# A change to a kernel

A Trainium2 kernel in raw Bass. Each change is traced through the code before it is run; then its result is given, and at the end why.

## The inputs

From the reference program:

~~~python
kernel_name = 'mk_xattn_ffn_d4_seqx_r8_039bb1'
~~~

The reference program's inputs, by name, type and shape:

~~~text
x: float32 [32, 128, 128]
ctx_768: float32 [32, 77, 96]
mask_BxS2_bk0: bool [32, 77]
L0_xattn_q_w: float32 [128, 128]
L0_xattn_q_b: float32 [128]
L0_xattn_kv_w: float32 [96, 256]
L0_xattn_kv_b: float32 [256]
L0_xattn_proj_w: float32 [128, 128]
L0_xattn_proj_b: float32 [128]
L0_ffn_gamma: float32 [128]
L0_ffn_beta: float32 [128]
L0_ffn_Wg: float32 [8, 128]
L0_ffn_bg: float32 [8]
L0_ffn_W1: float32 [8, 512, 128]
L0_ffn_b1: float32 [8, 512]
L0_ffn_W2: float32 [8, 128, 512]
L0_ffn_b2: float32 [8, 128]
L1_xattn_Wq: float32 [128, 1024]
L1_xattn_Wk: float32 [96, 1024]
L1_xattn_Wv: float32 [96, 1024]
L1_xattn_Wo: float32 [1024, 128]
L1_xattn_bo: float32 [128]
L1_ffn_Wg: float32 [128, 24]
L1_ffn_W1: float32 [24, 128, 512]
L1_ffn_b1: float32 [24, 512]
L1_ffn_W2: float32 [24, 512, 128]
L1_ffn_b2: float32 [24, 128]
L1_ffn_ln_hid_w: float32 [4, 512]
L1_ffn_ln_hid_b: float32 [4, 512]
L1_ffn_ln_out_w: float32 [128]
L1_ffn_ln_out_b: float32 [128]
L2_xattn_ln_x_g: float32 [96]
L2_xattn_ln_x_b: float32 [96]
L2_xattn_ln_l_g: float32 [128]
L2_xattn_ln_l_b: float32 [128]
L2_xattn_qn_g: float32 [64]
L2_xattn_kn_g: float32 [64]
L2_xattn_Wq: float32 [128, 128]
L2_xattn_Wkv: float32 [256, 96]
L2_xattn_Wlkv: float32 [256, 128]
L2_xattn_Wo: float32 [128, 128]
L2_xattn_bo: float32 [128]
L2_ffn_router_w: float32 [8, 128]
L2_ffn_w1: float32 [8, 128, 512]
L2_ffn_w2: float32 [8, 512, 128]
L3_xattn_Wq: float32 [128, 512]
L3_xattn_Wk: float32 [96, 512]
L3_xattn_Wv: float32 [96, 512]
L3_xattn_Wo: float32 [512, 128]
L3_xattn_bo: float32 [128]
L3_ffn_Wq: float32 [128, 128]
L3_ffn_bq: float32 [128]
L3_ffn_Wk: float32 [128, 128]
L3_ffn_bk: float32 [128]
L3_ffn_Wv: float32 [128, 128]
L3_ffn_bv: float32 [128]
L3_ffn_Wo: float32 [128, 128]
L3_ffn_bo: float32 [128]
L3_ffn_gW: float32 [128, 8]
L3_ffn_gb: float32 [8]
L3_ffn_W1: float32 [8, 128, 256]
L3_ffn_b1: float32 [8, 256]
L3_ffn_W2: float32 [8, 256, 128]
L3_ffn_b2: float32 [8, 128]
L3_ffn_ln1_g: float32 [128]
L3_ffn_ln1_b: float32 [128]
L3_ffn_ln2_g: float32 [128]
L3_ffn_ln2_b: float32 [128]
~~~

## The kernel

This version passes the check below. Parts that the changes do not touch are left out, as marked.

~~~python
from contextlib import ExitStack
import numpy as np
import concourse.bass as bass
from concourse import mybir
F32 = mybir.dt.float32
U8 = mybir.dt.uint8
U32 = mybir.dt.uint32
ALU = mybir.AluOpType
ACT = mybir.ActivationFunctionType
AX_X = mybir.AxisListType.X
P = 128
NBATCH = 32
NTURN = NBATCH // 4
NKEY = 77
# ... lines 15 to 25 left out
class Net:
# ... lines 27 to 29 left out
    def sb(self, name, shape, dt=F32):
        return self.ctx.enter_context(self.nc.sbuf_tensor(name, shape, dt))
# ... lines 32 to 42 left out
def wide_attention_stage(nc, net, spec, w, pre, kept, ready, early, post=None):
    name, heads, hd = spec["name"], spec["heads"], 64
    scale = float(hd) ** -0.5
    inner, NK, U = heads * hd, NKEY, 8
    NC, HU = inner // P, heads // U
    NU, TU = NBATCH * HU, 4 * HU
    VAR = HU
    singly = HU > 1
    with ExitStack() as ctx:
        def sb(n, shape, dt=F32):
            return ctx.enter_context(nc.sbuf_tensor(f"{name}_{n}", shape, dt))
# ... lines 54 to 56 left out
        score_ps = net.psum[:, 0:2, :]
        turn_bank, out_bank, proj_bank, prep_bank = net.banks[2:4], net.banks[4], net.banks[5], net.banks[6:8]
# ... lines 59 to 65 left out
        keys = [early.keys, sb("keys1", [P, heads, 4, NK])]
        vals = [early.vals, sb("vals1", [NK, 4, inner])]
        soft = [sb(f"soft{i}", [P, U, NK]) for i in range(4)]
        mx = [sb(f"mx{i}", [P, U]) for i in range(2)]
# ... lines 70 to 86 left out
        job_ps, keys_out, act_out = sem("job_ps"), sem("keys_out"), sem("act_out")
        scores_ready, max_ready, shifted = sem("scores_ready"), sem("max_ready"), sem("shifted")
        exp_done, sum_ready, inv_ready, probs_ready = sem("exp_done"), sem("sum_ready"), sem("inv_ready"), sem("probs_ready")
        turned, turned_out, values_done = sem("turned"), sem("turned_out"), sem("values_done")
# ... lines 91 to 125 left out
        TAIL = 10 if post else 3
        order = [job for n in range(NU + TAIL) for place in range(3) for job in jobs_at(n, place)]
        number = {job: k for k, job in enumerate(order)}
        def outs_by(job):
            some = [kind(j) in ("k", "l") for j in order[:number[job] + 1]]
            return sum(some), len(some) - sum(some)
        first_bank = [turn_bank[0], turn_bank[1], out_bank, proj_bank]
        S = 2
# ... lines 134 to 249 left out
        def maximum(dve, n):
            ps = score_ps[:, :, 0:4 * NK].rearrange("p r (j k) -> p r j k", j=4)
            dve.wait_ge(scores_ready, n + 1)
            dve.tensor_reduce(mx[n % 2][:, :].rearrange("p (r j) -> p r j", r=2), ps, AX_X, ALU.max).then_inc(max_ready, 1)
        def shift(dve, n):
            ps = score_ps[:, :, 0:4 * NK].rearrange("p r (j k) -> p r j k", j=4)
# ... lines 256 to 270 left out
        def take_others(act, t, j):
# ... lines 272 to 279 left out
            if what == "x":
                act.copy(xT[t % 2][:, :], bank[:, :]).then_inc(act_out, 1)
                return
            if not flat:
# ... lines 284 to 286 left out
                act.copy(vals[t % 2][:, b, 512 * c:512 * c + 512], bank[0:NK, :]).then_inc(act_out, 1)
# ... lines 288 to 292 left out
            act.copy(staged[i % S][0:m, :], bank[0:m, :]).then_inc(act_out, 1)
        def exponents(act, n):
            flat = soft[n % 4][:, :, :].rearrange("p h k -> p (h k)")
            act.wait_ge(shifted, n + 1)
# ... lines 297 to 300 left out
        def take_turned(act, n, i):
            act.wait_ge(turned, 2 * n + i + 1)
            act.copy(probsT[n % 2][:, 4 * i:4 * i + 4, :],
                     turn_bank[i][0:NK, :].rearrange("p (m t) -> p m t", m=4)).then_inc(turned_out, 1)
        def take_attention(act, n):
            act.wait_ge(values_done, n + 1)
            act.copy(attnT[n % 2][:, :, :], out_bank[:, :].rearrange("p (c t) -> p c t", c=4)).then_inc(attnT_ready, 1)
# ... lines 308 to 310 left out
        def add_bias(pool, t):
            after_normalize(pool, t)
            to = x[:, 4 * t:4 * t + 4, :]
            pool.tensor_tensor(to, to, bo[:, :].unsqueeze(1).to_broadcast([P, 4, P]), ALU.add).then_inc(biased, 1)
# ... lines 315 to 329 left out
        def do_job(pe, t, j):
            what, k = kind((t, j)), number[(t, j)]
            if k >= 2:
                by_dve, by_act = outs_by(order[k - 2])
                pe.wait_ge(keys_out, by_dve) if kind(order[k - 2]) in ("k", "l") else pe.wait_ge(act_out, by_act)
# ... lines 335 to 341 left out
            if what == "l":
                pe.wait_ge(act_out, outs_by((t, "t"))[1])
# ... lines 344 to 363 left out
        def scores(pe, n):
            g, u = n // HU, n % HU
            t, b = g // 4, g % 4
            pe.wait_ge(shifted, n)
            if t == 0 and u == 0:
                pe.wait_ge(first_tokens, b + 1)
            if t and b == 0:
                if t < ready:
                    pe.wait_ge(fetched[t % 2], 32 * HU * ((t + 1) // 2))
                by_dve, by_act = outs_by((t, tokens_at[t] if t < ready else scores_after[t]))
                pe.wait_ge(keys_out, by_dve)
                pe.wait_ge(act_out, by_act)
# ... lines 376 to 379 left out
        def turn_unit(pe, n, i):
# ... lines 381 to 384 left out
            if n:
                pe.wait_ge(turned_out, 2 * n + i - 1)
# ... lines 387 to 389 left out
        def values(pe, n):
            g, u = n // HU, n % HU
            t, b = g // 4, g % 4
            pe.wait_ge(turned_out, 2 * n + 2)
# ... lines 394 to 396 left out
            if b == 0 and u == 0 and t >= ready and not flat:
                pe.wait_ge(act_out, outs_by((t, len(in_turn) - 1))[1])
# ... lines 399 to 417 left out
        def _(sp):
            def fetch(t):
                if t >= 2:
                    sp.wait_ge(values_done, (t - 1) * TU)
                for u in range(HU):
                    sp.dma_start(keys[t % 2][:, U * u:U * u + U, :, :], kept["keys"][t, u, :, :, :, :]).then_inc(fetched[t % 2], 16)
# ... lines 424 to 430 left out
            for t in range(ready, NTURN if flat else ready):
                for j, (what, job) in enumerate(jobs_of[t]):
# ... lines 433 to 436 left out
                    sp.wait_ge(act_out, outs_by((t, j))[1])
# ... lines 438 to 479 left out
        def _(dve):
            picks = [Link(dve, pick_chain, t, 12) for t in range(NTURN)] if post else None
            for i in range(NC // 4 if ready < NTURN else 0):
                for odd in range(2):
                    dve.wait_ge(products_ps, NC // 4)
                    dve.tensor_copy(a[:, 8 * i + odd:8 * i + 8:2, :],
                                    net.banks[2 * i + odd][0:CTX, :].rearrange("p (h d) -> p h d", h=4)).then_inc(a_ready, 1)
# ... lines 487 to 558 left out
        def _(pe):
            for i in range(NC // 4 if ready < NTURN else 0):
                for c in range(4):
                    for odd in range(2):
                        rows = slice(64 * odd, 64 * odd + 64)
# ... lines 564 to 594 left out
def packed_attention_stage(nc, net, spec, w, later=None, first=None, behind=None):
    name, kind = spec["name"], spec["kind"]
    heads, hd = 16, 8
    scale = float(hd) ** -0.5
    own = kind == "self"
    NK, KD = (P, P) if own else (NKEY, CTX)
    with ExitStack() as ctx:
        def sb(n, shape, dt=F32):
            return ctx.enter_context(nc.sbuf_tensor(f"{name}_{n}", shape, dt))
# ... lines 604 to 608 left out
        score_ps = net.psum[:, 0:4, :]
        turn_bank, out_bank, prep_bank = net.banks[4:6], net.banks[6], net.banks[7]
# ... lines 611 to 615 left out
        qT = [sb(f"qT{i}", [P, 4 * P]) for i in range(2)]
        kbd = [sb(f"kbd{i}", [P, 4, 4, NK]) for i in range(2)]
        vals = [sb(f"vals{i}", [NK, 4, heads, 32]) for i in range(2)]
        soft = [sb(f"soft{i}", [P, heads, NK]) for i in range(4)]
        mx = [sb(f"mx{i}", [P, heads]) for i in range(2)]
# ... lines 621 to 631 left out
        scores_ready, max_ready, shifted = sem("scores_ready"), sem("max_ready"), sem("shifted")
# ... lines 633 to 637 left out
        turned, turned_out, values_done = sem("turned"), sem("turned_out"), sem("values_done")
# ... lines 639 to 657 left out
        def shift(dve, g):
            ps = score_ps[:, :, 0:4 * NK].rearrange("p r (j k) -> p r j k", j=4)
            dve.wait_ge(scores_ready, g + 1)
            dve.tensor_reduce(mx[g % 2][:, :].rearrange("p (r j) -> p r j", r=4), ps, AX_X, ALU.max).then_inc(max_ready, 1)
            dve.wait_ge(max_ready, g + 1)
            top = mx[g % 2][:, :].rearrange("p (r j) -> p r j", r=4).unsqueeze(3).to_broadcast([P, 4, 4, NK])
            dve.tensor_tensor(soft[g % 4][:, :, :].rearrange("p (r j) k -> p r j k", r=4), ps, top,
                              ALU.subtract).then_inc(shifted, 1)
        def row_sums(dve, g):
# ... lines 667 to 669 left out
            dve.tensor_reduce(rsum[g % 2][:, :], soft[g % 4][:, :, :], AX_X, ALU.add).then_inc(sum_ready, 1)
            dve.wait_ge(sum_ready, g + 1)
            dve.reciprocal(rinv[g % 2][:, :], rsum[g % 2][:, :]).then_inc(inv_ready, 1)
        def divide(dve, g):
            dve.wait_ge(values_done, g + 1)
            dve.reciprocal(recip[:, :], out_bank[:, 2 * P:3 * P]).then_inc(recip_ready, 1)
            dve.wait_ge(recip_ready, g + 1)
            dve.tensor_tensor(attnT[:, :], out_bank[:, 0:P], recip[:, :], ALU.mult).then_inc(attnT_ready, 1)
        def add(dve, g):
# ... lines 679 to 681 left out
            dve.tensor_tensor(dst[:, g, :], inp, out_bank[:, P:2 * P], ALU.add).then_inc(added, 1)
        def take_tokens(act, t):
            act.wait_ge(xT_ps, t + 1)
            act.copy(xT[:, :], prep_bank[:, :]).then_inc(xT_out, 1)
# ... lines 686 to 693 left out
        def take_queries(act, t):
            act.wait_ge(q_ps, t + 1)
            act.activation(qT[t % 2][:, :], prep_bank[:, :], ACT.Identity, bias=bq[:, 0:1]).then_inc(q_out, 1)
        def take_values(act, t):
            act.wait_ge(v_ps, t + 1)
            ps = prep_bank[0:NK, :].rearrange("p (b r j d) -> p b r j d", b=4, r=4, j=4)
# ... lines 700 to 703 left out
        def exponents(act, g):
            flat = soft[g % 4][:, :, :].rearrange("p h k -> p (h k)")
            act.wait_ge(shifted, g + 1)
            act.activation(flat, flat, ACT.Exp, scale=scale).then_inc(exp_done, 1)
        def take_turned(act, g, u):
            act.wait_ge(turned, g * 4 + u + 1)
            act.copy(probsT[g % 2][:, 4 * u:4 * u + 4, :],
                     turn_bank[u % 2][0:NK, :].rearrange("p (m t) -> p m t", m=4)).then_inc(turned_out, 1)
        def take_attention(act, g):
            act.wait_ge(values_done, g + 1)
            act.activation(attnT[:, :], out_bank[:, 0:P], ACT.Identity, bias=bv[:, 0:1]).then_inc(attnT_ready, 1)
# ... lines 715 to 717 left out
        def add_bias(pool, t):
# ... lines 719 to 724 left out
            pool.tensor_tensor(to, to, bo[:, :].unsqueeze(1).to_broadcast([P, 4, P]), ALU.add).then_inc(biased, 1)
# ... lines 726 to 742 left out
        def queries_job(pe, t):
            pe.wait_ge(k_out, t + 1)
            pe.matmul(prep_bank[:, :], wq[:, :], xT[:, :], start=True, stop=True).then_inc(q_ps, 1)
# ... lines 746 to 751 left out
        def scores(pe, g):
            t, b = g // 4, g % 4
            pe.wait_ge(shifted, g)
# ... lines 755 to 757 left out
            for r in range(4):
                rows = slice(32 * r, 32 * r + 32)
# ... lines 760 to 762 left out
        def turn_unit(pe, g, u):
            if u == 0:
                pe.wait_ge(exp_done if own else probs_ready, g + 1)
            if g or u >= 2:
                pe.wait_ge(turned_out, g * 4 + u - 1)
            for i in range(4):
                last = pe.transpose(turn_bank[u % 2][0:NK, i * P:(i + 1) * P], soft[g % 4][:, u * 4 + i, :], ident[:, :])
            last.then_inc(turned, 1)
        def values(pe, g):
            t, b = g // 4, g % 4
            pe.wait_ge(turned_out, g * 4 + 4)
# ... lines 774 to 779 left out
            for i in range(4):
                for u in range(4):
                    last = pe.matmul(out_bank[32 * u:32 * u + 32, 0:P], vals[t % 2][:, b, 4 * u + i, :],
                                     probsT[g % 2][:, 4 * u + i, :], start=(i == 0), stop=(i == 3))
            if own:
                for i in range(4):
                    for u in range(4):
                        last = pe.matmul(out_bank[32 * u:32 * u + 32, 2 * P:3 * P], ones[:, i, :],
                                         probsT[g % 2][:, 4 * u + i, :], start=(i == 0), stop=(i == 3))
            last.then_inc(values_done, 1)
        def value_bias(pe):
            pe.matmul(out_bank[:, P:2 * P], bv[:, 0:1].to_broadcast([P, P]), wo[:, 0, :], start=True,
                      stop=True).then_inc(bias_ps, 1)
        def project(pe, g):
            pe.wait_ge(attnT_ready, g + 1)
            pe.matmul(out_bank[:, P:2 * P], attnT[:, :], wo[:, 0, :], start=True, stop=True).then_inc(proj_done, 1)
# ... lines 796 to 844 left out
        def _(dve):
# ... lines 846 to 849 left out
            if own:
                dve.wait_ge(bias_ps, 1)
                dve.tensor_tensor(bo[:, :], bo[:, :], out_bank[:, P:2 * P], ALU.add).then_inc(bias_ready, 1)
# ... lines 853 to 916 left out
        def _(pe):
            if first:
                pe.wait_ge(first_loaded, 16 * len(first["loads"]))
            if own:
                value_bias(pe)
                warm_up(net, pe, turn_bank[0], 3)
            tokens_job(pe, 0)
            keys_job(pe, 0)
            if own:
                warm_up(net, pe, turn_bank[0], 2)
            queries_job(pe, 0)
            if own:
                warm_up(net, pe, turn_bank[0], 1)
# ... lines 930 to 964 left out
class Early:
    PIECES = 4
    def __init__(self, nc, net, ctx, name, heads, kept):
        self.keys = ctx.enter_context(nc.sbuf_tensor(f"{name}_keys0", [P, heads, 4, NKEY], F32))
        self.vals = ctx.enter_context(nc.sbuf_tensor(f"{name}_vals0", [NKEY, 4, 64 * heads], F32))
        self.net, self.name, self.kept, self.units = net, name, kept, heads // 8
# ... lines 971 to 973 left out
    def fetch(self, sp, k):
        u, i = divmod(k, self.PIECES)
        h = 8 * u + 2 * i
        sp.dma_start(self.keys[:, h:h + 2, :, :], self.kept["keys"][0, u, :, 2 * i:2 * i + 2, :, :]).then_inc(self.fetched, 16)
# ... lines 978 to 980 left out
class Latent:
    def __init__(self, nc, net, ctx, t):
        def sb(n, shape, dt=F32):
            return ctx.enter_context(nc.sbuf_tensor(f"L2_{n}", shape, dt))
        self.keys = sb("keys", [P, NBATCH, NKEY + P])
        self.values = sb("values", [NKEY, NBATCH, P])
        self.mask_row = sb("mask_row", [1, NBATCH, NKEY])
# ... lines 988 to 998 left out
class ContextKeys:
    def __init__(self, nc, net, ctx, latent, t):
        def sb(n, shape, dt=F32):
            return ctx.enter_context(nc.sbuf_tensor(f"L2c_{n}", shape, dt))
        def sem(n):
            return net.sem(f"L2c_{n}")
        self.net, self.latent, self.t = net, latent, t
        self.turn_bank, self.pair_bank = net.banks[6], net.banks[7]
# ... lines 1007 to 1014 left out
        self.turned, self.turned_out, self.pair_ready, self.v_out, self.k_out, self.squared = (
            sem(n) for n in ("turned", "turned_out", "pair_ready", "v_out", "k_out", "squared"))
# ... lines 1017 to 1022 left out
    def sp(self, sp):
        sp.dma_start(self.tok[:, :, :], self.t["ctx_tok"]).then_inc(self.loaded, 16)
        sp.dma_start(self.mask8[:, :], self.t["mask"]).then_inc(self.loaded, 16)
        for dst_ap, src in self.latent.loads:
# ... lines 1027 to 1029 left out
    def wait_weights(self, eng):
        eng.wait_ge(self.weights_loaded, 16 * len(self.latent.loads))
    def dve(self, dve, e):
        latent = self.latent
        if e == 0:
            dve.wait_ge(self.loaded, 32)
            dve.tensor_scalar(latent.mask_row[:, :, :], self.mask8[:, :].rearrange("p (b t) -> p b t", t=NKEY),
# ... lines 1037 to 1060 left out
        if j is not None:
            for i, bank in enumerate((self.pair_bank, self.turn_bank)):
# ... lines 1063 to 1066 left out
        if j is not None:
            dve.wait_ge(self.squared, 2 * j + 2)
            dve.tensor_reduce(self.length[j % 4][:, :], self.sq[j % 2][:, :, :].rearrange("p b (g d) -> p (b g) d", d=64),
                              AX_X, ALU.add).then_inc(self.summed, 1)
        j = self.at(e, 6)
        if j is not None:
# ... lines 1073 to 1075 left out
            dve.tensor_tensor(tokens, tokens, latent.offset[:, :].unsqueeze(1).to_broadcast([P, 4, P]), ALU.add)
        j = self.at(e, 7)
        if j is not None:
# ... lines 1079 to 1083 left out
            dve.tensor_tensor(k, k, length[:, :].unsqueeze(2).to_broadcast([NKEY, 8, 64]), ALU.mult).then_inc(self.scaled, 1)
        j = self.at(e, 9)
        if j is not None:
            dve.wait_ge(self.kT_ready, j + 1)
            dve.tensor_scalar(latent.keys[:, 4 * j:4 * j + 4, 0:NKEY],
                              self.pair_bank[:, 0:4 * NKEY].rearrange("p (b k) -> p b k", b=4),
                              latent.gq[:, 0:1], latent.gk[:, 0:1], ALU.mult, ALU.mult).then_inc(self.kT_out, 1)
    def act(self, act, e):
        latent = self.latent
# ... lines 1093 to 1103 left out
        if j is not None:
# ... lines 1105 to 1107 left out
            act.activation(self.cT[j % 2][:, :, :], self.turn_bank[0:CTX, 0:4 * NKEY].rearrange("p (b k) -> p b k", b=4),
                           ACT.Identity, scale=latent.ctx_g[:, 0:1], bias=latent.ctx_b[:, 0:1]).then_inc(self.turned_out, 1)
        j = self.at(e, 4)
        if j is not None:
            if j >= 2:
                act.wait_ge(self.summed, j - 1)
            for i, bank in enumerate((self.pair_bank, self.turn_bank)):
                ps = bank[0:NKEY, :].rearrange("p (b f) -> p b f", b=2)
                act.wait_ge(self.pair_ready, 2 * j + i + 1)
                act.copy(latent.values[:, 4 * j + 2 * i:4 * j + 2 * i + 2, :], ps[:, :, P:2 * P]).then_inc(self.v_out, 1)
                act.activation(self.sq[j % 2][:, 2 * i:2 * i + 2, :], ps[:, :, 0:P], ACT.Square).then_inc(self.squared, 1)
    def pe(self, pe, e):
        net, latent = self.net, self.latent
        j = self.at(e, 3)
        if j is not None:
            pe.wait_ge(self.normed, j + 1)
            self.taken(pe, 2 * j)
            for b in range(4):
                last = pe.transpose(self.turn_bank[0:CTX, b * NKEY:(b + 1) * NKEY], self.tok[:, 4 * j + b, :],
# ... lines 1127 to 1129 left out
        if j is not None:
            if j == 0:
                self.wait_weights(pe)
            pe.wait_ge(self.turned_out, j + 1)
            if j >= 3:
                pe.wait_ge(self.kT_out, j - 2)
            for i, bank in enumerate((self.pair_bank, self.turn_bank)):
                for b in range(2):
                    last = pe.matmul(bank[0:NKEY, 2 * P * b:2 * P * (b + 1)], self.cT[j % 2][:, 2 * i + b, :], latent.wkv[:, :],
# ... lines 1139 to 1154 left out
            pe.wait_ge(self.squared, pairs)
def latent_stage(nc, net, latent, before, behind):
    heads, NK, R = 2, NKEY + P, 4
    with ExitStack() as ctx:
        def sb(n, shape, dt=F32):
            return ctx.enter_context(nc.sbuf_tensor(f"L2x_{n}", shape, dt))
        def sem(n):
# ... lines 1162 to 1169 stand in the diff
        idle = sb("idle", [P, 1])
        xn = [sb(f"xn{i}", [P, 4, P]) for i in range(2)]; xT = sb("xT", [P, 4 * P])
        raw = [sb(f"raw{i}", [P, 4, 3 * P]) for i in range(R)]; sq = sb("sq", [P, 4, 2 * P])
        length = [sb(f"length{i}", [P, 4, 4]) for i in range(2)]; kn = sb("kn", [P, 4, P])
        qT = [sb(f"qT{i}", [P, 4 * P]) for i in range(2)]
        soft = [sb(f"soft{i}", [P, heads, NK]) for i in range(4)]
        mx, rsum, rinv = ([sb(f"{n}{i}", [P, heads]) for i in range(2)] for n in ("mx", "rsum", "rinv"))
# ... lines 1177 to 1179 left out
        E, wg = behind["E"], latent.wg
# ... lines 1181 to 1187 left out
        job_ps, keys_out, act_out = sem("job_ps"), sem("keys_out"), sem("act_out")
        squared, summed, length_ready, chain3, scaled = (
            sem(n) for n in ("squared", "summed", "length_ready", "chain3", "scaled"))
        scores_ready, max_ready, shifted = sem("scores_ready"), sem("max_ready"), sem("shifted")
        exp_done, inv_ready, probs_ready = sem("exp_done"), sem("inv_ready"), sem("probs_ready")
        turned, turned_out, values_done = sem("turned"), sem("turned_out"), sem("values_done")
# ... lines 1194 to 1204 left out
        HEAD, TAIL = -12, 7
        order = [job for n in range(HEAD, NBATCH + TAIL) for place in range(3) for job in jobs_at(n, place)]
        number = {job: k for k, job in enumerate(order)}
        def by_dve(job):
            return job[1] in ("k", "l")
        def outs_by(job):
            some = [by_dve(j) for j in order[:number[job] + 1]]
            return sum(some), len(some) - sum(some)
# ... lines 1213 to 1236 left out
        def gain(dve, t):
            for b in range(4):
                last = dve.scalar_tensor_tensor(y[:, b, :], y[:, b, :], ymean_var[:, b, 0:1], latent.gain[:, :],
# ... lines 1240 to 1273 left out
        def sum_squares(dve, t):
            tile = length[t % 2]
            dve.wait_ge(squared, t + 1)
            dve.tensor_reduce(tile[:, :, :].rearrange("p b g -> p (b g)"),
                              sq[:, :, :].rearrange("p b (g d) -> p (b g) d", d=64), AX_X, ALU.add).then_inc(chain3, 1)
# ... lines 1279 to 1281 left out
        def scale_keys(dve, t):
# ... lines 1283 to 1285 left out
            dve.tensor_tensor(kn[:, :, :].rearrange("p b (h d) -> p b h d", h=2),
                              raw[t % R][:, :, P:2 * P].rearrange("p b (h d) -> p b h d", h=2),
                              length[t % 2][:, :, 2:4].unsqueeze(3).to_broadcast([P, 4, 2, 64]), ALU.mult).then_inc(scaled, 1)
        def take_job(dve, job):
            if not by_dve(job):
                return
            t, what = job
            k = number[job]
# ... lines 1294 to 1302 stand in the diff
            for b in range(4):
                last = dve.bn_stats(stats2[:, b, :], x[:, 4 * t + b, :])
            link(last)
            dve.memset(idle[:, :], 0.0)
            for b in range(4):
                last = dve.bn_aggr(mean_var2[:, b, :], stats2[:, b, :])
            link(last)
            dve.tensor_scalar(rstd2[:, :], mean_var2[:, :, 1], EPS, None, ALU.add).then_inc(var2_ready, 1)
        def done_normalize(dve, t):
            dve.wait_ge(rstd2_ready, t + 1)
            for b in range(4):
                last = dve.tensor_scalar(behind["routed"].xn[:, 4 * t + b, :], x[:, 4 * t + b, :], mean_var2[:, b, 0:1],
                                         rstd2[:, b:b + 1], ALU.subtract, ALU.mult)
# ... lines 1316 to 1325 stand in the diff
            if n >= 2:
                dve.wait_ge(probs_ready, n - 1)
            dve.reciprocal(rinv[n % 2][:, :], rsum[n % 2][:, :]).then_inc(inv_ready, 1)
        def add(dve, g):
            dve.wait_ge(proj_done, g + 1)
            dve.wait_ge(biased, g // 4 + 1)
            dve.tensor_tensor(x[:, g, :], x[:, g, :], proj_bank[:, 0:P], ALU.add).then_inc(added, 1)
        def take_others(act, job):
            if by_dve(job):
# ... lines 1335 to 1341 stand in the diff
            elif what == "x":
                act.activation(xT[:, :], bank[:, :], ACT.Identity, scale=latent.lat_g[:, 0:1],
                               bias=latent.lat_b[:, 0:1]).then_inc(act_out, 1)
            elif what == "q":
                act.copy(qT[t % 2][:, :], bank[:, :]).then_inc(act_out, 1)
            else:
                b = int(what[1])
                if t >= R and b == 0:
                    act.wait_ge(values_done, 4 * (t - R + 1))
                act.copy(raw[t % R][:, b, :], bank[:, 0:3 * P]).then_inc(act_out, 1)
                if b == 3:
                    act.wait_ge(act_out, outs_by(job)[1])
                    act.wait_ge(summed, t)
                    act.activation(sq[:, :, :], raw[t % R][:, :, 0:2 * P], ACT.Square).then_inc(squared, 1)
        def exponents(act, n):
            t, b = n // 4, n % 4
            act.wait_ge(shifted, n + 1)
            for i in range(heads):
                tile = soft[n % 4][:, i, :]
# ... lines 1361 to 1365 left out
                if n == at:
                    act.wait_ge(made, 1)
                    act.activation(tile, tile, ACT.Sqrt).then_inc(done, 1)
        def weigh(act, n):
            act.wait_ge(inv_ready, n + 1)
            for i in range(heads):
                tile = soft[n % 4][:, i, :]
                last = act.activation(tile, tile, ACT.Copy, scale=rinv[n % 2][:, i:i + 1])
# ... lines 1374 to 1380 stand in the diff
            act.wait_ge(values_done, n + 1)
            act.copy(attnT[n % 2][:, :], out_bank[:, 0:P]).then_inc(attnT_ready, 1)
        def gather(pool, g):
            t, b = g // 4, g % 4
            if t >= 2 and b == 0:
                pool.wait_ge(combined, 2 * (t - 1))
            for k in range(2):
                pool.indirect_dma_start(got[t % 2][k][:, b, :], None, before["rows"][:, :],
# ... lines 1389 to 1400 left out
        def add_bias(pool, t):
            pool.wait_ge(normed, t + 1)
            to = x[:, 4 * t:4 * t + 4, :]
            pool.tensor_tensor(to, to, latent.bo[:, :].unsqueeze(1).to_broadcast([P, 4, P]), ALU.add).then_inc(biased, 1)
        def invert_done(pool, t):
            pool.wait_ge(var2_ready, t + 1)
            pool.tensor_tensor(rstd2[:, :], rstd2[:, :], net.minus_half[:, 0:4], ALU.pow).then_inc(rstd2_ready, 1)
# ... lines 1408 to 1417 stand in the diff
                    last = pe.transpose(bank[:, b * P:(b + 1) * P], behind["routed"].xn[:, 4 * t + b, :], ident[:, :])
            elif what == "l":
                pe.wait_ge(act_out, outs_by((t, "t"))[1])
                for b in range(4):
                    last = pe.matmul(bank[:, b * E:(b + 1) * E], lT[:, b * P:(b + 1) * P], wg[:, :], start=True, stop=True)
            elif what == "x":
                pe.wait_ge(normed, t + 1)
# ... lines 1425 to 1430 left out
                for b in range(4):
                    last = pe.transpose(bank[:, b * P:(b + 1) * P], kn[:, b, :], ident[:, :])
            else:
                b = int(what[1])
                if b == 0:
                    pe.wait_ge(act_out, outs_by((t, "x"))[1])
                last = pe.matmul(bank[:, 0:3 * P], xT[:, b * P:(b + 1) * P], wqkv[:, :], start=True, stop=True)
# ... lines 1438 to 1458 stand in the diff
            last.then_inc(turned, 1)
        def values(pe, n):
            t, b = n // 4, n % 4
            pe.wait_ge(turned_out, n + 1)
            pe.wait_ge(attnT_ready, n)
            for i in range(heads):
                out = out_bank[64 * i:64 * i + 64, 0:P]
                pe.matmul(out, latent.values[:, n, 64 * i:64 * i + 64], probs_ctx[n % 2][:, i, :], start=True, stop=False)
# ... lines 1467 to 1469 left out
        def project(pe, n):
            pe.wait_ge(attnT_ready, n + 1)
            pe.wait_ge(added, n)
            pe.matmul(proj_bank[:, 0:P], attnT[n % 2][:, :], latent.wo[:, :], start=True, stop=True).then_inc(proj_done, 1)
        def keep_warm(pe):
            pe.matmul(out_bank[:, P:4 * P], ident[:, :], ident[:, :].unsqueeze(1).to_broadcast([P, 3, P]), start=True, stop=True)
# ... lines 1476 to 1564 left out
def best(dve, link, net, scores, n, experts, top, hot, least):
    shape = [P, n, experts]
    index = net.index64[:, 0:experts].unsqueeze(1).to_broadcast(shape)
    link(dve.tensor_reduce(top, scores, AX_X, ALU.max))
    link(dve.tensor_tensor(hot, scores, top.unsqueeze(2).to_broadcast(shape), ALU.is_equal))
    link(dve.tensor_tensor(hot, hot, index, ALU.mult))
    link(dve.tensor_reduce(least, hot, AX_X, ALU.min))
    link(dve.tensor_tensor(hot, index, least.unsqueeze(2).to_broadcast(shape), ALU.is_equal))
# ... lines 1573 to 1577 left out
class Final:
    def __init__(self, nc, ctx, t):
        def sb(n, shape):
            return ctx.enter_context(nc.sbuf_tensor(f"L3f_{n}", shape, F32))
# ... lines 1582 to 1611 left out
def final_moe_stage(nc, net, final, out_dram, ctx):
    E, FC = 8, 2
    NU = NTURN * E
    parts = [(0, 1), (1, 2), (2, 4), (4, 8)]
    part_of = [next(q for q, (lo, hi) in enumerate(parts) if lo <= e < hi) for e in range(E)]
    def sb(n, shape, dt=F32):
        return ctx.enter_context(nc.sbuf_tensor(f"L3f_{n}", shape, dt))
# ... lines 1619 to 1621 left out
    hid_bank, y_bank, turn_bank, gate_bank = net.banks[0:4], net.banks[4:6], net.banks[6], net.banks[7]
# ... lines 1623 to 1664 left out
    def choose(dve, t, link):
# ... lines 1666 to 1668 left out
        link(dve.tensor_tensor(logits[:, :, :], gate_bank[:, 0:4 * E].rearrange("p (b e) -> p b e", b=4),
                               bg[:, :].unsqueeze(1).to_broadcast([P, 4, E]), ALU.add))
        top_two(dve, link, net, logits[:, :, :], 4, E, tiles)
        dve.tensor_tensor(expd[:, :, :], logits[:, :, :], tiles["top"][0].unsqueeze(2).to_broadcast([P, 4, E]),
                          ALU.subtract).then_inc(less_top, 1)
    def make_gates(dve, t, link):
        link(dve.tensor_tensor(both[:, :, :], tiles["hot"][0], tiles["hot"][1], ALU.add))
        dve.wait_ge(exp_done, t + 1)
        link(dve.tensor_reduce(small["total"][:, :], expd[:, :, :], AX_X, ALU.add))
        link(dve.reciprocal(small["share"][:, :], small["total"][:, :]))
        link(dve.tensor_tensor(expd[:, :, :], expd[:, :, :],
                               small["share"][:, :].unsqueeze(2).to_broadcast([P, 4, E]), ALU.mult))
# ... lines 1681 to 1685 left out
    def make_base(pool, t):
# ... lines 1687 to 1690 left out
        pool.tensor_tensor(to, xn[t % 2][:, :, :], g1[:, :].unsqueeze(1).to_broadcast(shape), ALU.mult).then_inc(scaled, 1)
        pool.wait_ge(scaled, t + 1)
        pool.tensor_tensor(to, to, be1[:, :].unsqueeze(1).to_broadcast(shape), ALU.add).then_inc(based, 1)
    def take_tokens(act, t):
# ... lines 1695 to 1697 left out
        act.activation(xT[t % 2][:, :], (turn_bank if t else gate_bank)[:, :], ACT.Identity, scale=g_col[:, 0:1],
# ... lines 1699 to 1708 left out
    def turn_tokens(pe, t):
# ... lines 1710 to 1714 left out
        bank = turn_bank if t else gate_bank
# ... lines 1716 to 1741 left out
    def run(ctx):
        def sb(n, shape, dt=F32):
            return ctx.enter_context(nc.sbuf_tensor(f"L3f_{n}", shape, dt))
# ... lines 1745 to 1756 left out
        def add_back(dve, t):
            dve.wait_ge(back_ps, t + 1)
            dve.wait_ge(based, t + 1)
            dve.tensor_tensor(acc[:, :, :], turn_bank[:, :].rearrange("p (b f) -> p b f", b=4), base[t % 3][:, :, :],
# ... lines 1761 to 1783 left out
        def finish(pool, t):
            shape = [P, 4, P]
            pool.wait_ge(out_normed, t + 1)
            pool.tensor_tensor(out_n[:, :, :], out_n[:, :, :], g2[:, :].unsqueeze(1).to_broadcast(shape),
                               ALU.mult).then_inc(out_scaled, 1)
            pool.wait_ge(out_scaled, t + 1)
            pool.tensor_tensor(out_n[:, :, :], out_n[:, :, :], be2[:, :].unsqueeze(1).to_broadcast(shape),
# ... lines 1791 to 1829 left out
        def turn_back(pe, t):
            pe.wait_ge(yT_ready, t + 1)
            pe.wait_ge(xT_ready, min(t + 3, NTURN))
            for b in range(4):
                last = pe.transpose(turn_bank[:, b * P:(b + 1) * P], yT[:, b * P:(b + 1) * P], ident[:, :])
# ... lines 1835 to 1929 left out
class Routed:
    def __init__(self, nc, ctx, name, tiles, xn=None, wide=0):
        def sb(n, shape, dt=F32):
            return ctx.enter_context(nc.sbuf_tensor(f"{name}_{n}", shape, dt))
# ... lines 1934 to 1942 left out
class Chosen:
    def __init__(self, nc, ctx, name, experts):
        def sb(n, shape):
            return ctx.enter_context(nc.sbuf_tensor(f"{name}_{n}", shape, F32))
# ... lines 1947 to 1949 left out
class KeysAhead:
    def __init__(self, nc, net, ctx, name, w, heads, kept, banks, pieces, sets=2):
        def sb(n, shape, dt=F32):
            return ctx.enter_context(nc.sbuf_tensor(f"{name}_{n}", shape, dt))
        def sem(n):
            return net.sem(f"{name}_{n}")
        self.net, self.w, self.kept, self.banks, self.pieces = net, w, kept, banks, pieces
        self.rounds, self.sets = heads // 8, sets
        self.a = sb("a", [CTX, heads, P])
        self.keys = [sb(f"keys{i}", [P, 8, 4, NKEY]) for i in range(sets)]
# ... lines 1960 to 1962 left out
    def pe_products(self, pe):
        for i in range(self.rounds):
            if i:
                pe.wait_ge(self.a_out, 2 * i)
            for c in range(4):
                for odd in range(2):
                    rows = slice(64 * odd, 64 * odd + 64)
# ... lines 1970 to 1972 left out
    def act_products(self, act):
        for i in range(self.rounds):
            act.wait_ge(self.products_ps, i + 1)
            for odd in range(2):
                act.copy(self.a[:, 8 * i + odd:8 * i + 8:2, :],
                         self.banks[odd][0:CTX, :].rearrange("p (h d) -> p h d", h=4)).then_inc(self.a_out, 1)
# ... lines 1979 to 2006 left out
    def sp_piece(self, sp, k):
        t, u = self.pieces[k]
        sp.wait_ge(self.out, 12 * (k + 1))
        sp.dma_start(self.kept["keys"][t, u, :, :, :, :], self.keys[k % self.sets][:, :, :, :]).then_inc(self.stored[k % self.sets], 16)
# ... lines 2011 to 2014 left out
def route(nc, net, name, E, capacity, routed, logits, beside=None, first=0, lead=0, chosen=None):
    grouped, wide = capacity is not None, routed.wide
    whole_sum = grouped or wide
    with ExitStack() as ctx:
        def sb(n, shape, dt=F32):
            return ctx.enter_context(nc.sbuf_tensor(f"{name}r_{n}", shape, dt))
# ... lines 2021 to 2037 left out
        H, CHUNKS = routed.tiles, 4
# ... lines 2039 to 2055 left out
        banks = [net.banks[2 * r:2 * r + 2] if grouped else [net.banks[0]] for r in range(len(sets))]
# ... lines 2057 to 2192 left out
        def _(pool):
# ... lines 2194 to 2196 left out
            if grouped:
                for q in range(4):
                    rows = slice(32 * q, 32 * q + 32)
# ... lines 2200 to 2239 left out
def chunk_experts(nc, net, w1_dram, w2_dram, routed, rows_dram, early):
    E, FC, N = 8, 4, 4
    with ExitStack() as ctx:
        def sb(n, shape, dt=F32):
            return ctx.enter_context(nc.sbuf_tensor(f"L2e_{n}", shape, dt))
# ... lines 2245 to 2247 left out
        rows = [sb(f"rows{i}", [P, 4, P]) for i in range(N)]; xT = [sb(f"xT{i}", [P, 4 * P]) for i in range(2)]
        hT = [sb(f"hT{i}", [P, FC, 4 * P]) for i in range(2)]; y = [sb(f"y{i}", [P, 4, P]) for i in range(2)]
        hid_bank, y_bank, turn_bank = net.banks[0:4], net.banks[4:6], net.banks[6:8]
# ... lines 2251 to 2278 left out
        def _(pool):
            for h in range(2 * E):
                if h >= N:
                    pool.wait_ge(xT_ps, h - N + 1)
                for q in range(4):
                    gather_tile(pool, net, routed, 4 * h + q, rows[h % N][:, q, :]).then_inc(gathered[h % N], 16)
# ... lines 2285 to 2297 left out
        def _(dve):
            def take_turned(h):
                dve.wait_ge(xT_ps, h + 1)
                dve.tensor_copy(xT[h % 2][:, :], turn_bank[h % 2][:, :]).then_inc(xT_ready, 1)
# ... lines 2302 to 2349 left out
def norm_and_logits(nc, net, t, routed, logits):
    E = 8
    with ExitStack() as ctx:
        def sb(n, shape, dt=F32):
            return ctx.enter_context(nc.sbuf_tensor(f"L0n_{n}", shape, dt))
# ... lines 2355 to 2362 left out
        turn_bank, gate_bank = net.banks[0:2], net.banks[2:4]
        loaded, chain, var_ready, rstd_ready, scaled, normed = (
            sem(n) for n in ("loaded", "chain", "var_ready", "rstd_ready", "scaled", "normed"))
        turned, turned_out, logits_ps, logits_out, grown = (
# ... lines 2367 to 2458 left out
def gated_experts(nc, net, w1_dram, w2_dram, gain, routed, rows_dram, early):
    FC, Q, N, R = 4, 2, 6, 4
    T = TILES_0
    with ExitStack() as ctx:
        def sb(n, shape, dt=F32):
            return ctx.enter_context(nc.sbuf_tensor(f"L0e_{n}", shape, dt))
# ... lines 2465 to 2468 left out
        rows = [sb(f"rows{i}", [P, Q, P]) for i in range(N)]; xT = [sb(f"xT{i}", [P, Q * P]) for i in range(2)]
        hT = [sb(f"hT{i}", [P, FC, Q * P]) for i in range(2)]; y = [sb(f"y{i}", [P, Q, P]) for i in range(R)]
        hid_bank, y_bank, turn_bank = net.banks[0:4], net.banks[4:6], net.banks[6:8]
# ... lines 2472 to 2474 left out
        turned, turned_out, hid_ready, hid_out, y_ready, y_out = (
# ... lines 2476 to 2571 left out
def hidden_experts(nc, net, w1_dram, b1_dram, routed, rows_dram, latent, t):
    E, FF, Q, N, H = 24, 512, 3, 4, 4
    with ExitStack() as ctx:
        def sb(n, shape, dt=F32):
            return ctx.enter_context(nc.sbuf_tensor(f"L1h_{n}", shape, dt))
# ... lines 2577 to 2579 left out
        rows = [sb(f"rows{i}", [P, Q, P]) for i in range(N)]; xT = [sb(f"xT{i}", [P, Q * P]) for i in range(2)]
        hid = [sb(f"hid{i}", [P, Q, FF]) for i in range(N)]
        hid_bank, turn_bank = net.banks[0:H], net.banks[4:6]
# ... lines 2583 to 2655 left out
def mix_hidden(nc, net, gain_dram, offset_dram, routed, rows_dram, mixed_dram, beside):
    FF, G, M, W = 512, 7, 6, 4
    NP = NBATCH // 2
    with ExitStack() as ctx:
        def sb(n, shape, dt=F32):
            return ctx.enter_context(nc.sbuf_tensor(f"L1m_{n}", shape, dt))
# ... lines 2662 to 2778 left out
def output_experts(nc, net, w2_dram, b2_dram, mixed_dram, routed, rows_dram):
    E, FF, Q, FC, N = 24, 512, 3, 4, 3
    with ExitStack() as ctx:
        def sb(n, shape, dt=F32):
            return ctx.enter_context(nc.sbuf_tensor(f"L1o_{n}", shape, dt))
# ... lines 2784 to 2788 left out
        turn_bank, y_bank = net.banks[0:4], net.banks[4:6]
# ... lines 2790 to 2874 left out
def build(nc, t, out, stages):
    with ExitStack() as ctx:
        net = Net(nc, ctx)
        net.x = net.sb("x", [P, NBATCH, P])
        net.ident = net.sb("ident", [P, P])
        net.index64 = net.sb("index64", [P, 24])
        net.ones_row = net.sb("ones_row", [1, P])
        net.minus_half = net.sb("minus_half", [P, NBATCH])
        net.psum = ctx.enter_context(nc.psum_tensor("banks", [P, 8, 512], F32))
        net.banks = [net.psum[:, i, :] for i in range(8)]
        net.t = t
        net.diag = net.sb("diag", [P, 4])
# ... lines 2887 to 2894 left out
        net.iota = net.sb("iota", [P, P]); net.ids = net.sb("ids", [P, NBATCH])
        ws, laters = keep("L3s", {k: "L3s_" + k for k in packed_shapes(P)}, packed_shapes(P), ctx)
        net.context = ahead.enter_context(nc.sbuf_tensor("context", [CTX, NBATCH, NKEY], F32))
# ... lines 2898 to 2906 left out
        net.xn_rows = nc.dram_tensor("xn_rows", (NBATCH * P, P), F32).ap()
        net.hidden1 = nc.dram_tensor("hidden1", (SLOTS_1 + 1, 512), F32).ap()
        net.mixed1 = nc.dram_tensor("mixed1", (NBATCH * P, 512), F32).ap()
        net.rows1 = nc.dram_tensor("rows1", (SLOTS_1 + 1, P), F32).ap()
# ... lines 2911 to 2913 left out
        net.rows0 = nc.dram_tensor("rows0", (SLOTS_0, P), F32).ap()
        net.rows2 = nc.dram_tensor("rows2", (SLOTS_2, P), F32).ap()
# ... lines 2916 to 2922 left out
        def spec(layer, heads, kind="cross"):
# ... lines 2924 to 2926 left out
        with ExitStack() as part:
# ... lines 2928 to 2951 left out
            with ExitStack() as inner:
                latent = Latent(nc, net, inner, t)
# ... lines 2954 to 3046 left out
~~~

## The check

Each version is built for the chip and then run in the instruction-level simulator with its race detector on. The run must end, and the outputs must be finite and agree with the reference within bounds. A version can fail by a data race, a semaphore race, a deadlock, NaN or inf, wrong values, a read of memory that it has not written, or a refusal by the build. The simulator fills memory that was never written with NaN and refuses most reads of bytes that still belong to an earlier tile.

## Change 1, to the kernel above

~~~diff
--- before.py
+++ after.py
@@ -1162,8 +1162,8 @@
             return net.sem(f"L2x_{n}")
         x, ident = net.x, net.ident
         keys, wqkv = latent.keys, latent.wqkv
-        score_ps = net.psum[:, 0:2, :]
-        turn_bank, out_bank, proj_bank, prep_bank = net.banks[2:4], net.banks[4], net.banks[5], net.banks[6:8]
+        score_ps = [net.psum[:, 0:2, 0:NK], net.psum[:, 2:4, 0:NK]]
+        turn_bank, out_bank, proj_bank, prep_bank = net.banks[4], net.banks[5], net.banks[6], net.banks[7]
         got = [[sb(f"got{i}{k}", [P, 4, P]) for k in range(2)] for i in range(2)]
         y = sb("y", [P, 4, P]); ystats = sb("ystats", [P, 4, 6]); ymean_var = sb("ymean_var", [P, 4, 2]); yrstd = sb("yrstd", [P, 4])
         stats = sb("stats", [P, 4, 6]); mean_var = sb("mean_var", [P, 4, 2]); rstd = sb("rstd", [P, 4])
@@ -1294,9 +1294,9 @@
             dve.wait_ge(job_ps, k + 1)
             if what == "l":
                 dve.tensor_copy(behind["logits"][:, :, 4 * t:4 * t + 4],
-                                prep_bank[k % 2][:, 0:4 * E].rearrange("p (b e) -> p e b", b=4)).then_inc(keys_out, 1)
+                                prep_bank[:, 0:4 * E].rearrange("p (b e) -> p e b", b=4)).then_inc(keys_out, 1)
             else:
-                dve.tensor_scalar(keys[:, 4 * t:4 * t + 4, NKEY:NK], prep_bank[k % 2][:, :].rearrange("p (b k) -> p b k", b=4),
+                dve.tensor_scalar(keys[:, 4 * t:4 * t + 4, NKEY:NK], prep_bank[:, :].rearrange("p (b k) -> p b k", b=4),
                                   latent.gq[:, 0:1], latent.gk[:, 0:1], ALU.mult, ALU.mult).then_inc(keys_out, 1)
         def done_variances(dve, t):
             link = Link(dve, chain2, t, 2)
@@ -1316,10 +1316,10 @@
             last.then_inc(normed2, 1)
         def maximum(dve, n):
             dve.wait_ge(scores_ready, n + 1)
-            dve.tensor_reduce(mx[n % 2][:, :], score_ps[:, :, 0:NK], AX_X, ALU.max).then_inc(max_ready, 1)
+            dve.tensor_reduce(mx[n % 2][:, :], score_ps[n % 2], AX_X, ALU.max).then_inc(max_ready, 1)
         def shift(dve, n):
             dve.wait_ge(max_ready, n + 1)
-            dve.tensor_tensor(soft[n % 4][:, :, :], score_ps[:, :, 0:NK], mx[n % 2][:, :].unsqueeze(2).to_broadcast([P, heads, NK]),
+            dve.tensor_tensor(soft[n % 4][:, :, :], score_ps[n % 2], mx[n % 2][:, :].unsqueeze(2).to_broadcast([P, heads, NK]),
                               ALU.subtract).then_inc(shifted, 1)
         def invert_sums(dve, n):
             dve.wait_ge(exp_done, n + 1)
@@ -1335,7 +1335,7 @@
                 return
             t, what = job
             k = number[job]
-            bank = prep_bank[k % 2]
+            bank = prep_bank
             act.wait_ge(job_ps, k + 1)
             if what == "t":
                 act.copy(lT[:, :], bank[:, :]).then_inc(act_out, 1)
@@ -1374,7 +1374,7 @@
             last.then_inc(probs_ready, 1)
         def take_turned(act, n):
             act.wait_ge(turned, n + 1)
-            ps = turn_bank[n % 2][:, :].rearrange("p (m t) -> p m t", m=4)
+            ps = turn_bank[:, :].rearrange("p (m t) -> p m t", m=4)
             act.copy(probs_lat[n % 2][:, :, :], ps[:, 0:2, :])
             act.copy(probs_ctx[n % 2][:, :, :], ps[0:NKEY, 2:4, :]).then_inc(turned_out, 1)
         def take_attention(act, n):
@@ -1408,10 +1408,10 @@
         def do_job(pe, job):
             t, what = job
             k = number[job]
-            if k >= 2:
-                dve_outs, act_outs = outs_by(order[k - 2])
-                pe.wait_ge(keys_out, dve_outs) if by_dve(order[k - 2]) else pe.wait_ge(act_out, act_outs)
-            bank = prep_bank[k % 2]
+            if k:
+                dve_outs, act_outs = outs_by(order[k - 1])
+                pe.wait_ge(keys_out, dve_outs) if by_dve(order[k - 1]) else pe.wait_ge(act_out, act_outs)
+            bank = prep_bank
             if what == "t":
                 pe.wait_ge(normed2, t + 1)
                 for b in range(4):
@@ -1438,21 +1438,22 @@
             last.then_inc(job_ps, 1)
         def scores(pe, n):
             t, b = n // 4, n % 4
-            pe.wait_ge(shifted, n)
+            if n >= 2:
+                pe.wait_ge(shifted, n - 1)
             if b == 0:
                 pe.wait_ge(keys_out, outs_by((t, "k"))[0])
                 pe.wait_ge(act_out, outs_by((t, "q"))[1])
             for i in range(heads):
                 rows = slice(64 * i, 64 * i + 64)
-                pe.matmul(score_ps[:, i, 0:NK], qT[t % 2][rows, b * P:(b + 1) * P], keys[rows, n, :], start=True, stop=False)
+                pe.matmul(score_ps[n % 2][:, i, :], qT[t % 2][rows, b * P:(b + 1) * P], keys[rows, n, :], start=True, stop=False)
             for i in range(heads):
-                last = pe.matmul(score_ps[:, i, 0:NKEY], net.ones_row[:, :], latent.mask_row[:, n, :], start=False, stop=True)
+                last = pe.matmul(score_ps[n % 2][:, i, 0:NKEY], net.ones_row[:, :], latent.mask_row[:, n, :], start=False, stop=True)
             last.then_inc(scores_ready, 1)
         def turn_probs(pe, n):
             pe.wait_ge(probs_ready, n + 1)
-            if n >= 2:
-                pe.wait_ge(turned_out, n - 1)
-            bank = turn_bank[n % 2]
+            if n:
+                pe.wait_ge(turned_out, n)
+            bank = turn_bank
             for i in range(heads):
                 pe.transpose(bank[:, i * P:(i + 1) * P], soft[n % 4][:, i, NKEY:NK], ident[:, :])
                 last = pe.transpose(bank[0:NKEY, (2 + i) * P:(3 + i) * P], soft[n % 4][:, i, 0:NKEY], ident[:, :])
~~~

### Trace

1. Hunks in order.
- Names: `score_ps` becomes two views, banks 0-1 and banks 2-3, each [128, 2, 205]; `turn_bank` becomes bank 4, `out_bank` bank 5, `proj_bank` bank 6, `prep_bank` bank 7 (previously 2-3, 4, 5, 6-7).
- `take_job`: both DVE reads lose the index `[k % 2]`.
- `maximum` and `shift`: read `score_ps[n % 2]`.
- `take_others`: `bank = prep_bank`.
- `take_turned`: one `turn_bank`.
- `do_job`: the wait moves from `order[k - 2]` to `order[k - 1]`, and starts at k = 1.
- `scores`: waits `shifted >= n - 1` from n = 2, and writes `score_ps[n % 2]`.
- `turn_probs`: waits `turned_out >= n` from n = 1.

2. Shapes. NK = 77 + 128 = 205 fp32, or 820 bytes, inside a 2048-byte bank. `score_ps[n % 2][:, i, :]` is [128, 205] in bank 2(n % 2) + i, one head per bank. `maximum` reads [128, 2, 205] over X and writes `mx[n % 2]` of [128, 2]. `shift` has one PSUM tensor input, one SBUF broadcast and an SBUF output, so at most one tensor comes from PSUM. `turn_bank[:, :]` is [128, 512] and splits as m=4 by 128; `ps[0:NKEY, 2:4, :]` stays valid. The `prep_bank[:, :]` views have the same [128, 512] form that an indexed bank had. All operands are legal.

3. Do the eight banks overlap? 0-1, 2-3, 4, 5, 6 and 7 are disjoint and cover exactly eight. `keep_warm` writes `out_bank[:, P:4 * P]`, which follows the name to bank 5, columns 128-511, beside the `values` output at columns 0-127. That pairing is the one that existed in bank 4, and the order of those calls is in left-out lines the diff does not touch.

4. Score reuse. `scores(0)` writes banks 0-1 and `scores(1)` banks 2-3, with no wait. `scores(2)` returns to banks 0-1 and waits `shifted >= 1`, which is the increment of `shift(0)`, the last reader of that pair. At n = 17 the wait is 16, given by `shift(15)`, on banks 2-3. At n = 31 it is 30, given by `shift(29)`. `maximum` of the same unit precedes its `shift`, through `max_ready`. So a PE write never meets a DVE read in one bank; while DVE reads pair 0, PE writes pair 1.

5. Accumulation. Within one unit, head 0 starts in one bank and head 1 in another; each mask matmul with `start=False` adds to columns 0-76 of its own bank. The Trainium skill's PSUM page says a first matmul clears the written-bits over its whole bank and quadrants only. Unit n+1 starts in other banks, so nothing of unit n is cleared. The next start in the same banks is unit n+2.

6. Did the old `shifted >= n` protect something else? Take `mx[n % 2]`: `maximum(n)` overwrites what `shift(n - 2)` reads. `maximum(n)` waits `scores_ready >= n + 1`; `scores(n)` waited `shifted >= n - 1`, the end of `shift(n - 2)`. For n = 2: `shift(0)` ends, `scores(2)` runs, `maximum(2)` writes `mx[0]`. The chain is closed by semaphores.

7. Take `soft[n % 4]`: `shift(4)` overwrites `soft[0]`, read last by `turn_probs(0)` on PE. `shift(4)` waits `max_ready >= 5`, hence `scores_ready >= 5`. Matmuls complete in issue order on PE, as the TensorE page has it, so it needs `turn_probs(0)` issued before `scores(4)`. The loop that places the calls is left out, but it is not in the diff, and that reliance did not pass through the weakened wait: the old value 4 spoke only of `shift(3)`. `weigh(0)` and `exponents(0)` precede `turn_probs(0)` through `probs_ready`.

8. Take `qT[t % 2]` and `keys`. Scores of the first unit of a turn still wait on `outs_by((t, "k"))[0]` and `outs_by((t, "q"))[1]`. A rewrite of `qT` by turn t+2 follows that job's matmul on PE, which lies after the older scores in PE order. `keys[:, 4 * t:4 * t + 4, NKEY:NK]` is written once per turn. The run-ahead of one unit does not reach these.

9. Prep bank. Job 0 has no wait for an earlier job's drain. Job 1 waits for job 0's drain: `outs_by(order[0])` counts DVE and ACT outs through job 0, and the wait picks the semaphore of the engine that drained it. If job 5 is a `k` job and job 6 an ACT job, job 6 waits `keys_out` at the count including job 5; job 7 waits `act_out` at the count including job 6. Each counter has one incrementing engine, so no foreign increment meets the wait. For a `b == 3` job the increment sits on the bank copy; the later `Square` reads `raw`, not the bank. `take_job` and `take_others` wait `job_ps >= k + 1`, and job k+1 cannot write before the drain ends, so bank 7 has one user at a time.

10. Turn bank. `turn_probs(1)` waits `turned_out >= 1`, the second copy of `take_turned(0)`; the first copy sits before it on ACT, a strict FIFO queue. At n = 31 the wait is 31. `probs_lat[n % 2]` and `probs_ctx[n % 2]` remain two deep: `take_turned(n)` comes after `turned` n+1, and the PE reads of `values(n - 2)` lie in PE order.

11. Could the shallower banks deadlock? `turn_probs(n)` needs `take_turned(n - 1)`, whose only PE need is `turn_probs(n - 1)`. ACT meets `take_turned(n - 1)` ahead of `take_turned(n)`, so a cycle would need an ACT call before `take_turned(n - 1)` that awaits PE work after `turn_probs(n)`.

12. Jobs: PE job k needs the drain of job k-1. A cycle needs that drain to sit, on DVE or ACT, behind a wait for PE work issued after job k. The candidate is `act.wait_ge(values_done, 4 * (t - R + 1))` in the first `raw` copy: for t = 4 it needs 4, from `values(3)`. PE would stop at the next job until ACT passes, so `values(3)` must lie before that next job on PE, one job tighter than before. `jobs_at` and the loops are left out, so this is not settled. `order` walks three places per step from n = -12, so turn 4 may start its jobs about step 4, but the printed lines do not fix the place of the first `raw` job or the lag of `values`.

13. The other drains are of the same form: ACT or DVE may sit in `exponents(n)` or `maximum(n)`, both needing `scores(n)`. If PE issues two jobs of a step before `scores(n)` and the drains come after `maximum(n)`, it hangs. `scores(n)` itself now waits for one unit less, which loosens one edge.

14. Weighing. The riskiest new accesses are the score writes with PE running one unit ahead; they are closed by `pe.wait_ge(shifted, n - 1)` together with the `n % 2` pairs. The single prep and turn banks are closed by the `order[k - 1]` wait and `turned_out >= n`. No race, wrong value or illegal operand follows from printed lines. The remaining danger is a hang from tighter job coupling in the unseen loops. The forecast is a pass, with deadlock as the main alternative.

Verdict before the run: it passes the check (chance of passing: 76 in 100).

### Result

The version passed the check. It also gave the right result on a Trainium2 chip.

## Why change 1 passed

A near version failed with a data race:

~~~text
PsumBankConflict: PSUM bank conflict (core 0): DVE READ(banks) and the earlier PE WRITE(banks) both use PSUM bank 0, partitions 0-31, and nothing orders them: the earlier instruction is PE instruction #4632 and engine DVE is only synchronized with PE instructions through #4628.
Prior Instruction I-17610 :  PE Matmult out=[dt.float32@banks_set+256:[[4096, 128], [1, 77]]] in=[dt.float32@L2_mask_row_set+77:[[2464, 1], [1, 77]], dt.float32@ones_row_set:[[128, 1], [1, 128]]] start_tensor_calc=False stop_tensor_calc=True tile_size=(32, 128) tile_position=(0, 0) 
[cut]
~~~

From that version to this one (the hunks that bear on the fault; 5 others are left out):

~~~diff
--- before.py
+++ after.py
@@ -1163,6 +1163,6 @@
         x, ident = net.x, net.ident
         keys, wqkv = latent.keys, latent.wqkv
-        score_ps = [net.psum[:, 0:2, 256 * k:256 * k + NK] for k in range(2)]
-        turn_bank, out_bank, proj_bank, prep_bank = net.banks[2:4], net.banks[4], net.banks[5], net.banks[6:8]
+        score_ps = [net.psum[:, 0:2, 0:NK], net.psum[:, 2:4, 0:NK]]
+        turn_bank, out_bank, proj_bank, prep_bank = net.banks[4], net.banks[5], net.banks[6], net.banks[7]
         got = [[sb(f"got{i}{k}", [P, 4, P]) for k in range(2)] for i in range(2)]
         y = sb("y", [P, 4, P]); ystats = sb("ystats", [P, 4, 6]); ymean_var = sb("ymean_var", [P, 4, 2]); yrstd = sb("yrstd", [P, 4])
~~~

The easiest place to break is the score wait, now one unit looser: `pe.wait_ge(shifted, n - 1)` from n = 2. While DVE runs `maximum(0)` and `shift(0)` on `score_ps[0]`, no wait in `scores` holds PE back from `scores(1)`. What keeps that overlap legal is `score_ps = [net.psum[:, 0:2, 0:NK], net.psum[:, 2:4, 0:NK]]`: unit 1 writes banks 2-3 while DVE reads banks 0-1. `scores(2)` returns to banks 0-1 only after `shifted >= 1`.

The near version used `net.psum[:, 0:2, 256 * k:256 * k + NK]`. Its units had disjoint columns, 0-204 and 256-460, but shared banks 0 and 1. The message shows PE at `banks_set+256` with `L2_mask_row_set+77`, which is the first mask matmul of unit 1, in bank 0. It says DVE is synchronized with PE only through #4628, and the write is #4632. The DVE read is likely `maximum(0)` or `shift(0)`; the message does not name it.

The deciding rule, in the message and on the Trainium skill's PSUM page, is that order is needed per bank and quadrant, not per address. Before change 1, `pe.wait_ge(shifted, n)` supplied it. The chip pass is reported separately from the simulator's; no chip run of the near version is shown.

The trace in hindsight. The forecast was right. Step 4 decided it: separate bank pairs, with reuse held by `shifted`. Its words "with no wait" are false of `scores(0)`: b = 0 there, so it waits on `keys_out` and `act_out`. Only `scores(1)` has no wait in the printed lines, and the conclusion stands. Steps 7, 8 and 10 leaned on PE order in left-out loops. Steps 12 and 13 left open a hang from the single prep bank because `jobs_at` and the loops are unseen; the result settles that none occurs, without showing their order.

To carry over. When a wait is loosened so that PE fills the next score tile while DVE still reads the last, check that the two tiles lie in different PSUM banks; disjoint columns of one bank still need an order.
